# A change to a kernel

A Trainium2 kernel in Tile for eight cores. Each change is traced through the code before it is run; then its result is given, and at the end why.

## The inputs

From the reference program:

~~~python
kernel_name = 'mk_recurrent_d1_jaxref_r8_056844'
~~~

The reference program's inputs, by name, type and shape, before any split over the cores:

~~~text
L0_attn_x: bfloat16 [1, 2048, 128]
L0_attn_Wq: bfloat16 [128, 1024]
L0_attn_Wk: bfloat16 [128, 1024]
L0_attn_Wv: bfloat16 [128, 1024]
L0_attn_Wo: bfloat16 [1024, 128]
L0_attn_W_feat: bfloat16 [64, 128]
L0_ffn_Wr1: bfloat16 [128, 32]
L0_ffn_br1: bfloat16 [32]
L0_ffn_Wr2: bfloat16 [32, 8]
L0_ffn_br2: bfloat16 [8]
L0_ffn_Ws1: bfloat16 [128, 512]
L0_ffn_bs1: bfloat16 [512]
L0_ffn_Ws2: bfloat16 [512, 128]
L0_ffn_bs2: bfloat16 [128]
L0_ffn_We1: bfloat16 [8, 128, 512]
L0_ffn_be1: bfloat16 [8, 512]
L0_ffn_We2: bfloat16 [8, 512, 128]
L0_ffn_be2: bfloat16 [8, 128]
~~~

## The kernel

This version passes the check below.

~~~python
import ml_dtypes
import numpy as np
import concourse.bass as bass
import concourse.tile as tile
from concourse import mybir
F32 = mybir.dt.float32
BF16 = mybir.dt.bfloat16
ACT = mybir.ActivationFunctionType
ALU = mybir.AluOpType
AX = mybir.AxisListType
C8 = ("core_a", "core_b", "hbm")
def input_shard_spec():
    return {
        "L0_attn_x": (None, C8, None),
        "L0_attn_Wq": (None, C8),
        "L0_attn_Wk": (None, C8),
        "L0_attn_Wv": (None, C8),
    }
SCHEDULE = """
R0.b0 K0.b1 LX.A R0c.V K1.b2 K0c.V Q0.b0 K1c.V R1.b1 V0.b2 K0s.V A0 R1c.V V0c.V Q0c.V B0 R2.b2 R2c.V
K2.b1 V1.b0 K1s.G Ra.V A0x.A K2c.V B0x.A Q1.b2 H0 Q0s.G Rb.V Q1c.V V1c.V A1 C0 H0e.A P2.G Q3.b1 Rx.A
Rc.V K3.b2 A1x.A Q3c.V Q1s.G Q3s.G V3.b0 H1 B1 C0x.A Rd.V K3c.V H1e.A C1 H2 Re.V K3s.G S00.b2 B1x.A
Q2.b1 V3c.V Rf.V H2e.V C1x.A V2.b0 H3 S00m.V V2c.V H3e.A C3 K2s.G Ry.A Q2c.V C3x.A Rg.V B3 H4 S11.b2
H4e.V S01.b1 Q2s.V S01m.V S10.b0 H5 S10m.V S11m.V Rh.V A2 B3x.A C2 H5e.A H6 H6e.V Y01.b1 Y01d.V
Y10.b0 P6.G A2x.A S31.b2 Ri.V C2x.A Y10d.V H7 Y01r.V Rj.V Y10r.V S31m.V H7e.A Y01u.V A3 A3x.A Y10u.V
B2 H8 P5.G Y11.b2 H8e.V Y00.b1 R3.b0 Y11d.V Y11r.V Y00d.V B2x.A H9 H9e.A P4.G P1.G Y11u.V Y00r.V F1
S30.b2 H10 R3c.V Y00u.V F5 H10e.V LS.A S20.b1 H11 S30m.V P7.G H11e.A P3.G G8.b0 S20m.V F1x.A G8a.V
G0.b2 H12 T0.b1 G0a.V S21.b0 F7 H12e.A F5x.A H13 G1.b2 T0c.V Y20.b1 H13e.A S21m.V H14 G1a.V F3 F7x.A
Y20d.V Y20r.V H14e.A Y21.b0 Y20u.V F3x.A Y30.b2 Y21d.V Y30d.V F2 Y21r.V Y31.b1 F6 Y30r.V Y21u.V
T2.b0 Y30u.V Y31d.V F2x.A Y31r.V T1.b2 Y31u.V T1c.V F4 T3.b1 T2c.A G3.b0 T3c.A XX G2.b2 G7.b1 G3a.V
G2a.V G7a.V F6x.A G5.b0 F4x.A G6.b2 G5a.V G6a.V G4.b1 G4a.V W0.b0 g0.A g1.A W1.b2 m0.V m1.V a0.V
END.V
"""
class InOrder:
    def __init__(self, tc, eng):
        self.tc, self.eng = tc, eng
    def __getattr__(self, name):
        fn = getattr(self.eng, name)
        def call(*args, **kwargs):
            return self.tc.keep_in_program_order(fn(*args, **kwargs))
        return call
def kernel(tc, ins, outs):
    nc = tc.nc
    pe, act_e, dve, pool = (InOrder(tc, e) for e in (nc.tensor, nc.scalar, nc.vector, nc.gpsimd))
    out = outs[0]
    x_in = ins["L0_attn_x"]
    groups = [list(range(8))]
    HD, NF, P, D = 64, 128, 128, 128
    V1 = HD + 1
    NC = 16
    zrow = nc.inline_tensor(np.zeros((1, 9, 512), ml_dtypes.bfloat16), name="zero_row")
    with tc.sbuf_pool(name="const", bufs=1) as cp, \
         tc.sbuf_pool(name="work", bufs=1) as wp, \
         tc.psum_pool(name="psum", bufs=1) as pp:
        def big(name="big"):
            return pp.tile([P, 2, 512], F32, name=name, tag="big", bufs=2)
        def small(shape, dt=F32, tag="b0"):
            return pp.tile(shape, dt, name=tag, tag=tag, bufs=1)
        xt = cp.tile([P, 2, D], BF16, name="xt")
        wq = cp.tile([P, P], BF16, name="wq")
        wk = cp.tile([P, P], BF16, name="wk")
        wv = cp.tile([P, P], BF16, name="wv")
        wf = cp.tile([P, NF], BF16, name="wf")
        w1 = cp.tile([P, 9, 512], BF16, name="w1")
        wl = cp.tile([P, 9, 512], BF16, name="wl")
        w1f = cp.tile([P, 9, 512], BF16, name="w1f")
        w2 = cp.tile([P, 9, 4, D], BF16, name="w2")
        wr1 = cp.tile([P, 32], BF16, name="wr1")
        br1b = cp.tile([32, 1], BF16, name="br1b")
        wr2b = cp.tile([33, 8], BF16, name="wr2b")
        b2 = cp.tile([9, D], BF16, name="b2")
        wo = cp.tile([P, 8, D], BF16, name="wo")
        We1 = ins["L0_ffn_We1"].rearrange("e c i -> c e i")
        We2 = ins["L0_ffn_We2"].rearrange("e (p j) c -> p e j c", j=4)
        def bcast(ap2d):
            return ap2d.broadcast_to([P] + list(ap2d.shape[1:]))
        Ws1 = ins["L0_ffn_Ws1"].rearrange("c (o i) -> c o i", o=1)
        def load_w1(eng, lo, hi):
            src = Ws1 if lo == 8 else We1[:, lo:hi, :]
            eng.dma_start(out=w1[1:P, lo:hi, :], in_=src[1:P])
            eng.dma_start(out=wl[1:P, lo:hi, :], in_=src[0:1].broadcast_to([P - 1, hi - lo, 512]))
        nc.sync.dma_start(out=xt[:], in_=x_in[0].rearrange("(p t) d -> p t d", t=2))
        load_w1(nc.scalar, 8, 9)
        nc.sync.dma_start(out=wl[0:1, :, :], in_=zrow[:, :, :])
        nc.sync.dma_start(out=w1[0:1, 8, :], in_=ins["L0_ffn_bs1"].rearrange("(o i) -> o i", o=1))
        nc.sync.dma_start(out=w1[0:1, 0:8, :], in_=ins["L0_ffn_be1"].rearrange("(o e) i -> o e i", o=1))
        load_w1(nc.sync, 0, 1)
        nc.sync.dma_start(out=wk[:], in_=ins["L0_attn_Wk"][:, :])
        nc.sync.dma_start(out=wq[:], in_=ins["L0_attn_Wq"][:, :])
        nc.sync.dma_start(out=wf[0:64, :], in_=ins["L0_attn_W_feat"][:, :])
        nc.sync.dma_start(out=wf[64:128, :], in_=ins["L0_attn_W_feat"][:, :])
        nc.sync.dma_start(out=wv[:], in_=ins["L0_attn_Wv"][:, :])
        nc.sync.dma_start(out=wr1[:], in_=ins["L0_ffn_Wr1"][:, :])
        nc.sync.dma_start(out=wr2b[0:32, :], in_=ins["L0_ffn_Wr2"][:, :])
        nc.sync.dma_start(out=wr2b[32:33, :], in_=ins["L0_ffn_br2"].rearrange("(o e) -> o e", o=1))
        nc.sync.dma_start(out=br1b[:], in_=ins["L0_ffn_br1"].rearrange("(p o) -> p o", o=1))
        nc.sync.dma_start(out=b2[0:8, :], in_=ins["L0_ffn_be2"][:, :])
        nc.sync.dma_start(out=b2[8:9, :], in_=ins["L0_ffn_bs2"].rearrange("(o c) -> o c", o=1))
        nc.sync.dma_start(out=w2[:, 8], in_=ins["L0_ffn_Ws2"].rearrange("(p j) c -> p j c", j=4))
        for lo, hi in ((1, 3), (3, 5), (5, 8)):
            load_w1(nc.sync, lo, hi)
        nc.sync.dma_start(out=w2[:, 0:4], in_=We2[:, 0:4])
        nc.sync.dma_start(out=w2[:, 4:8], in_=We2[:, 4:8])
        nc.sync.dma_start(out=wo[:], in_=ins["L0_attn_Wo"].rearrange("(b p) c -> p b c", p=P))
        zz = cp.tile([P, 512], BF16, name="zz")
        dve.memset(zz[:], 0.0)
        warm = big()
        for i in range(8):
            pe.matmul(warm[:, i % 2, :], zz[:, 0:P], zz[:], start=True, stop=True)
        r1 = wp.tile([33, 256], F32, name="r1")
        wt = wp.tile([P, 2, 9], F32, name="wt")
        wtT = wp.tile([9, 256], BF16, name="wtT")
        epst = cp.tile([P, 1], F32, name="epst")
        dve.memset(epst[:], 1e-5)
        neg = cp.tile([P, NF], BF16, name="neg")
        dve.memset(neg[:], -0.5)
        dve.memset(r1[32:33, :], 1.0)
        dve.memset(wt[:, :, 8:9], 1.0)
        wsc = cp.tile([P, 1], F32, name="wsc")
        act_e.activation(wsc[:], epst[:], ACT.Sqrt)
        ones = cp.tile([P, P], F32, name="ones")
        pool.memset(ones[:], 1.0)
        ident = cp.tile([P, P], BF16, name="ident")
        pool.affine_select(out=ident[:], in_=ones[:], compare_op=ALU.is_equal, fill=0.0,
                                base=0, pattern=[[-1, P]], channel_multiplier=1)
        ident_f = cp.tile([P, P], F32, name="ident_f")
        pool.affine_select(out=ident_f[:], in_=ones[:], compare_op=ALU.is_equal, fill=0.0,
                                base=0, pattern=[[-1, P]], channel_multiplier=1)
        cm = cp.tile([P, 4, P], F32, name="cm")
        for i in range(4):
            pool.affine_select(out=cm[:, i, :], in_=ones[:], compare_op=ALU.is_ge, fill=0.0,
                                    base=0, pattern=[[1, P]], channel_multiplier=-1)
        vaug = wp.tile([P, NC, 2, V1], BF16, name="vaug")
        pool.memset(vaug[:, :, :, HD:V1], 1.0 / NF)
        def fold(e, eng):
            eng.tensor_tensor(out=w1f[:, e, :], in0=w1[:, e, :], in1=wl[:, e, :], op=ALU.subtract)
        fold(8, pool)
        xnT = wp.tile([P, 256], BF16, name="xnT")
        xnF = wp.tile([P, 256], BF16, name="xnF")
        xlT = wp.tile([P, 256], BF16, name="xlT")
        xh = wp.tile([P, 2, D], BF16, name="xh")
        xn = wp.tile([P, 2, D], F32, name="xn")
        xl = wp.tile([P, 2, D], BF16, name="xl")
        st = wp.tile([P, 2, 6], F32, name="st")
        mv = wp.tile([P, 2, 2], F32, name="mv")
        rs = wp.tile([P, 2, 1], F32, name="rs")
        for t in range(2):
            dve.bn_stats(out=st[:, t, :], in_=xt[:, t, :])
            dve.bn_aggr(out=mv[:, t, :], in_=st[:, t, :])
        act_e.activation(rs[:], mv[:, :, 1:2], ACT.Sqrt, bias=epst[:])
        dve.reciprocal(rs[:], rs[:])
        tp = small([P, 2, P], BF16)
        for t in range(2):
            dve.tensor_scalar(out=xh[:, t, :], in0=xt[:, t, :], scalar1=mv[:, t, 0:1], scalar2=rs[:, t, :],
                                    op0=ALU.subtract, op1=ALU.mult)
            pe.transpose(tp[:, t, :], xh[:, t, :], ident[:])
        act_e.copy(xnT[:].rearrange("c (p t) -> c t p", t=2), tp[:])
        dve.tensor_copy(xnF[:], xnT[:])
        dve.memset(xnF[0:1, :], 1.0)
        fold(0, dve)
        XA = [wp.tile([P, 8, P], BF16, name=f"XA{u}") for u in range(2)]
        with tc.collective(replica_groups=groups, shared_outs=[x[:] for x in XA], sems=2) as cc:
            incs = [cc.remote_dma_broadcast_einops(XA[u][:], xnT[:, u * P:(u + 1) * P], remote_sem=cc.sems[u], repeat="R p f -> S p R f") for u in range(2)]
            for u in range(2):
                cc.wait_inc(cc.sems[u], incs[u], acquire=[XA[u][:]])
        for t in range(2):
            dve.tensor_scalar(out=xn[:, t, :], in0=xt[:, t, :], scalar1=mv[:, t, 0:1], scalar2=rs[:, t, :],
                                    op0=ALU.subtract, op1=ALU.mult)
        dve.tensor_tensor(out=xl[:], in0=xn[:], in1=xh[:], op=ALU.subtract)
        br1f = cp.tile([32, 1], F32, name="br1f")
        pool.tensor_copy(br1f[:], br1b[:])
        wr2f = cp.tile([33, 8], F32, name="wr2f")
        pool.tensor_copy(wr2f[:], wr2b[:])
        facc = wp.tile([P, 2, D], F32, name="facc")
        acts = {}
        tiles = {}
        def ffn1(e):
            ps = tiles["F", e] = big()
            psv = ps[:].rearrange("p a (b n) -> p (a b) n", b=2)
            for j in range(4):
                pe.matmul(psv[:, j, :], w1f[:, e, :].rearrange("p (m j) -> p j m", j=4)[:, j, :], xnF[:], start=True, stop=True)
        def ffn1_act(e):
            ps = tiles.pop(("F", e))
            act = acts[e] = wp.tile([P, 4, 256], BF16, name=f"act{e}")
            act_e.activation(act[:], ps[:].rearrange("p a (b n) -> p (a b) n", b=2), ACT.Silu)
        def ffn2(e, bank):
            act = acts[e]
            po = tiles["G", e] = small([P, 2, D], tag=bank)
            for t in range(2):
                if e == 8:
                    pe.matmul(po[:, t, :], wtT[:, t * P:(t + 1) * P], b2[:], start=True, stop=False)
                for j in range(4):
                    pe.matmul(po[:, t, :], act[:, j, t::2], w2[:, e, j, :], start=(e != 8 and j == 0), stop=(j == 3))
        def ffn2_acc(e):
            po = tiles.pop(("G", e))
            if e == 8:
                dve.tensor_copy(facc[:], po[:])
                return
            for t in range(2):
                dve.scalar_tensor_tensor(out=facc[:, t, :], in0=po[:, t, :], scalar=wt[:, t, e:e + 1], in1=facc[:, t, :], op0=ALU.mult, op1=ALU.add)
        warm = small([P, 256], tag="b1")
        for i in range(6):
            pe.matmul(warm[:], xnT[:, 0:P], xnT[:], start=True, stop=True)
        for e in (8, 0):
            ffn1(e)
            ffn1_act(e)
        def rt(nm, n=8):
            return wp.tile([P, 2, n], F32, name=nm)
        L, m8, dd, ex, pg, ge, us = (rt(n) for n in ("L", "m8", "dd", "ex", "pg", "ge", "us"))
        sm, ss = rt("sm", 1), rt("ss", 1)
        b8 = [P, 2, 8]
        def router(step, bank):
            def pst(shape, dt=F32):
                tiles["R"] = small(shape, dt, tag=bank)
                return tiles["R"]
            if step == "0":
                ps = pst([P, 2, P], BF16)
                for t in range(2):
                    pe.transpose(ps[:, t, :], xl[:, t, :], ident[:])
            elif step == "0c":
                dve.tensor_copy(xlT[:].rearrange("c (p t) -> c t p", t=2), tiles["R"][:])
            elif step == "1":
                ps = pst([32, 256])
                pe.matmul(ps[:], wr1[:], xnT[:], start=True, stop=False)
                pe.matmul(ps[:], wr1[:], xlT[:], start=False, stop=True)
            elif step == "1c":
                dve.tensor_scalar(out=r1[0:32, :], in0=tiles["R"][:], scalar1=br1f[:], scalar2=0.0, op0=ALU.add, op1=ALU.max)
            elif step == "2":
                lg = pst([P, 2, 8])
                for t in range(2):
                    pe.matmul(lg[:, t, :], r1[:, t::2], wr2f[:], start=True, stop=True)
            elif step == "2c":
                dve.tensor_copy(L[:], tiles["R"][:])
            elif step == "a":
                for t in range(2):
                    dve.max(out=m8[:, t, :], in_=L[:, t, :])
            elif step == "b":
                dve.tensor_tensor(out=dd[:], in0=L[:], in1=m8[:, :, 0:1].broadcast_to(b8), op=ALU.subtract)
                dve.tensor_tensor(out=ge[:], in0=L[:], in1=m8[:, :, 1:2].broadcast_to(b8), op=ALU.is_ge)
            elif step == "x":
                act_e.activation(ex[:], dd[:], ACT.Exp)
            elif step == "c":
                dve.reduce_sum(sm[:], ex[:], axis=AX.X)
            elif step == "d":
                dve.reciprocal(sm[:], sm[:])
            elif step == "e":
                dve.tensor_tensor(out=pg[:], in0=ex[:], in1=sm[:].broadcast_to(b8), op=ALU.mult)
            elif step == "f":
                dve.tensor_tensor(out=pg[:], in0=pg[:], in1=sm[:].broadcast_to(b8), op=ALU.subtract)
            elif step == "y":
                act_e.activation(us[:], pg[:], ACT.Exp, scale=0.5)
            elif step == "g":
                dve.tensor_tensor(out=us[:], in0=us[:], in1=ge[:], op=ALU.mult)
            elif step == "h":
                dve.reduce_sum(ss[:], us[:], axis=AX.X)
            elif step == "i":
                dve.reciprocal(ss[:], ss[:])
            elif step == "j":
                dve.tensor_tensor(out=wt[:, :, 0:8], in0=us[:], in1=ss[:].broadcast_to(b8), op=ALU.mult)
            elif step == "3":
                ps = pst([9, 256])
                for t in range(2):
                    pe.transpose(ps[:, t * P:(t + 1) * P], wt[:, t, :], ident_f[:])
            elif step == "3c":
                dve.tensor_copy(wtT[:], tiles["R"][:])
        def tokens(g):
            return XA[g % 2][:].rearrange("c r s -> c (r s)")[:, (g // 2) * 512:(g // 2 + 1) * 512]
        def chunk(g, i):
            return 8 * (g // 2) + 2 * i + g % 2
        G4 = 4
        kb = wp.tile([P, G4, 512], BF16, name="kb")
        ks = wp.tile([P, G4, 512], BF16, name="ks")
        qb = wp.tile([P, G4, 512], BF16, name="qb")
        qs = wp.tile([P, G4, 512], BF16, name="qs")
        kp = wp.tile([P, G4, 2, 4, NF], BF16, name="kp")
        kpT = wp.tile([P, G4, 2, 512], BF16, name="kpT")
        qpT = wp.tile([P, G4, 2, 512], BF16, name="qpT")
        sc = wp.tile([P, NC, 2, P], BF16, name="sc")
        Pf = wp.tile([P, NC, 2, V1], BF16, name="Pf")
        yb = wp.tile([P, NC, 2, HD], BF16, name="yb")
        YT = wp.tile([P, 8, 256], BF16, name="YT")
        pS = pp.tile([P, 2, V1], F32, name="pS")
        R = [slice(0, 64), slice(64, 128)]
        dn = wp.tile([P, NC, 2, 1], F32, name="dn")
        yall = wp.tile([P, 8, 256], BF16, name="yall")
        gs = wp.tile([P, 2, D], F32, name="gs")
        res = wp.tile([P, 2, D], BF16, name="res")
        pr = wp.tile([P, 2, D], F32, name="pr")
        engines = {"A": act_e, "V": dve, "G": pool}
        def copy(eng, dst, src, scale=None):
            if eng == "A":
                act_e.copy(dst, src) if scale is None else act_e.mul(dst, src, scale)
            elif scale is None:
                engines[eng].tensor_copy(dst, src)
            else:
                engines[eng].tensor_scalar(out=dst, in0=src, scalar1=scale, scalar2=None, op0=ALU.mult)
        def proj(kind, G, what, arg):
            w, b, s = {"K": (wk, kb, ks), "Q": (wq, qb, qs)}[kind]
            if what == "":
                ps = tiles[kind, G] = small([P, 512], tag=arg)
                pe.matmul(ps[:], w[:], tokens(G), start=True, stop=True)
            elif what == "c":
                copy(arg, b[:, G, :], tiles.pop((kind, G))[:])
            else:
                engines[arg].tensor_tensor(out=s[:, G, :], in0=b[:, G, :], in1=b[:, G, :], op=ALU.mult)
        def vproj(G, what, arg):
            if what == "":
                ps = tiles["V", G] = small([P, 4, P], tag=arg)
                for i in range(4):
                    pe.matmul(ps[:, i, :], tokens(G)[:, i * P:(i + 1) * P], wv[:], start=True, stop=True)
            else:
                ps = tiles.pop(("V", G))
                copy(arg, vaug[:, 4 * G:4 * G + 4, :, 0:HD], ps[:].rearrange("p i (a e) -> p i a e", a=2), 1.0 / NF)
        def feat_k(G, what):
            if what == "":
                ps = tiles["A", G] = big()
                psv = ps[:].rearrange("p a (i f) -> p a i f", i=4)
                for i in range(4):
                    tk = slice(i * P, (i + 1) * P)
                    for a in range(2):
                        pe.matmul(psv[:, a, i, :], kb[R[a], G, tk], wf[R[a], :], start=True, stop=False)
                    for a in range(2):
                        pe.matmul(psv[:, a, i, :], ks[R[a], G, tk], neg[R[a], :], start=False, stop=True)
            else:
                act_e.activation(kp[:, G], tiles.pop(("A", G))[:].rearrange("p a (i f) -> p a i f", i=4), ACT.Exp)
        def feat_T(kind, G, what):
            b, s, f = {"B": (kb, ks, kpT), "C": (qb, qs, qpT)}[kind]
            if what == "":
                ps = tiles[kind, G] = big()
                for a in range(2):
                    pe.matmul(ps[:, a, :], wf[R[a], :], b[R[a], G, :], start=True, stop=False)
                for a in range(2):
                    pe.matmul(ps[:, a, :], neg[R[a], :], s[R[a], G, :], start=False, stop=True)
            else:
                act_e.activation(f[:, G], tiles.pop((kind, G))[:], ACT.Exp)
        def scores(G, h, what, arg):
            if what == "":
                ps = tiles["S", G, h] = small([P, 2, 2, P], tag=arg)
                for i in range(2):
                    tk = slice((2 * h + i) * P, (2 * h + i + 1) * P)
                    for a in range(2):
                        pe.matmul(ps[:, i, a, :], kpT[:, G, a, tk], qpT[:, G, a, tk], start=True, stop=True)
            else:
                c = 4 * G + 2 * h
                ps = tiles.pop(("S", G, h))
                dve.tensor_tensor(out=sc[:, c:c + 2], in0=ps[:], in1=cm[:].rearrange("p (i a) k -> p i a k", i=2), op=ALU.mult)
        def chain(c, what, arg):
            if what == "":
                g, i = 2 * (c // 8) + c % 2, c % 8 // 2
                for a in range(2):
                    pe.matmul(pS[:, a, :], kp[:, g, a, i, :], vaug[:, 4 * g + i, a, :], start=(c == 0 and a == 0), stop=True, skip_group_check=True)
            else:
                copy(arg, Pf[:, c + 1], pS[:])
        def yout(G, h, what, arg):
            c0 = 4 * G + 2 * h
            d = dn[:, c0:c0 + 2]
            if what == "":
                ps = tiles["Y", G, h] = small([P, 2, 2, V1], tag=arg)
                for i in range(2):
                    c, q = chunk(G, 2 * h + i), c0 + i
                    tk = slice((2 * h + i) * P, (2 * h + i + 1) * P)
                    for a in range(2):
                        pe.matmul(ps[:, i, a, :], sc[:, q, a, :], vaug[:, q, a, :], start=True, stop=(c == 0))
                        if c > 0:
                            pe.matmul(ps[:, i, a, :], qpT[:, G, a, tk], Pf[:, c, a, :], start=False, stop=True)
            elif what == "d":
                dve.tensor_scalar(out=d, in0=tiles["Y", G, h][:, :, :, HD:V1], scalar1=1e-6, scalar2=None, op0=ALU.add)
            elif what == "r":
                dve.reciprocal(d, d)
            else:
                ps = tiles.pop(("Y", G, h))
                dve.tensor_tensor(out=yb[:, c0:c0 + 2], in0=ps[:, :, :, 0:HD], in1=d.broadcast_to([P, 2, 2, HD]), op=ALU.mult)
        def ytr(G, what, arg):
            if what == "":
                ps = tiles["T", G] = small([P, 4, P], BF16, tag=arg)
                for i in range(4):
                    pe.transpose(ps[:, i, :], yb[:, 4 * G + i].rearrange("p a e -> p (a e)"), ident[:])
            else:
                v, u = G // 2, G % 2
                copy(arg, YT[:, 4 * v:4 * v + 4, u * P:(u + 1) * P], tiles.pop(("T", G))[:])
        def exchange():
            with tc.collective(replica_groups=groups, shared_outs=[yall[:]], sems=1) as cc:
                (recv,) = cc.sems
                inc = cc.remote_dma_broadcast_einops(yall[:], YT[:], remote_sem=recv, rearrange="R P S F -> S P R F")
                cc.wait_inc(recv, inc, acquire=[yall[:]])
        def wout(t, bank):
            pw = tiles["W", t] = small([P, D], tag=bank)
            for hp in range(8):
                pe.matmul(pw[:], yall[:, hp, t::2], wo[:, hp, :], start=(hp == 0), stop=(hp == 7))
        def finish(step, t):
            if step == "g":
                act_e.activation(gs[:, t, :], facc[:, t, :], ACT.Silu)
            elif step == "m":
                dve.tensor_tensor(out=pr[:, t, :], in0=tiles["W", t][:], in1=gs[:, t, :], op=ALU.mult)
            else:
                dve.tensor_tensor(out=res[:, t, :], in0=pr[:, t, :], in1=xt[:, t, :], op=ALU.add)
        for token in SCHEDULE.split():
            name, _, arg = token.partition(".")
            k, rest = name[0], name[1:]
            if name == "XX":
                exchange()
            elif k == "W":
                wout(int(rest), arg)
            elif k in "gma" and rest in ("0", "1"):
                finish(k, int(rest))
            elif k == "L":
                act_e.activation(wsc[:], epst[:], ACT.Exp if rest == "X" else ACT.Silu)
            elif name == "END":
                finish("a", 1)
            elif k in "KQ":
                proj(k, int(rest[0]), rest[1:], arg)
            elif k == "V":
                vproj(int(rest[0]), rest[1:], arg)
            elif k == "A":
                feat_k(int(rest[0]), rest[1:])
            elif k in "BC":
                feat_T(k, int(rest[0]), rest[1:])
            elif k == "S":
                scores(int(rest[0]), int(rest[1]), rest[2:], arg)
            elif k == "H":
                chain(int(rest.rstrip("e")), "e" if rest.endswith("e") else "", arg)
            elif k == "Y":
                yout(int(rest[0]), int(rest[1]), rest[2:], arg)
            elif k == "T":
                ytr(int(rest[0]), rest[1:], arg)
            elif k == "R":
                router(rest, arg)
            elif k == "P":
                fold(int(rest), pool)
            elif k == "F":
                ffn1_act(int(rest[0])) if rest.endswith("x") else ffn1(int(rest))
            elif k == "G":
                ffn2_acc(int(rest[0])) if rest.endswith("a") else ffn2(int(rest), arg)
        every = wp.tile([P, 8, 2 * D], BF16, name="every")
        with tc.collective(replica_groups=groups, shared_outs=[every[:]], sems=1) as cc:
            (recv,) = cc.sems
            inc = cc.remote_dma_broadcast_einops(every[:], res[:].rearrange("p t d -> p (t d)"), remote_sem=recv, repeat="R p f -> S p R f")
            cc.wait_inc(recv, inc, acquire=[every[:]])
        nc.sync.dma_start(out=out[0].rearrange("(r p t) d -> p r (t d)", r=8, t=2), in_=every[:])
~~~

## The check

Each version is built for the chip and then run in the instruction-level simulator with its race detector on. The run must end, and the outputs must be finite and agree with the reference within bounds. A version can fail by a data race, a semaphore race, a deadlock, NaN or inf, wrong values, a read of memory that it has not written, or a refusal by the build. The simulator fills memory that was never written with NaN and refuses most reads of bytes that still belong to an earlier tile. Tile gives a tile its slot at its first write; tiles of one tag take their slots in the order in which the code first writes them, while other ready work may be reordered; a deadlock over slots is found when the kernel is built.

## Change 1, to the kernel above

~~~diff
--- before.py
+++ after.py
@@ -17,14 +17,14 @@
         "L0_attn_Wv": (None, C8),
     }
 SCHEDULE = """
-R0.b0 K0.b1 LX.A R0c.V K1.b2 K0c.V Q0.b0 K1c.V R1.b1 V0.b2 K0s.V A0 R1c.V V0c.V Q0c.V B0 R2.b2 R2c.V
+K0.b1 LX.A K1.b2 R0.b0 R0c.V BR.G P0.G K0c.V Q0.b0 K1c.V R1.b1 V0.b2 K0s.V A0 R1c.V V0c.V Q0c.V B0 R2.b2 R2c.V
 K2.b1 V1.b0 K1s.G Ra.V A0x.A K2c.V B0x.A Q1.b2 H0 Q0s.G Rb.V Q1c.V V1c.V A1 C0 H0e.A P2.G Q3.b1 Rx.A
 Rc.V K3.b2 A1x.A Q3c.V Q1s.G Q3s.G V3.b0 H1 B1 C0x.A Rd.V K3c.V H1e.A C1 H2 Re.V K3s.G S00.b2 B1x.A
 Q2.b1 V3c.V Rf.V H2e.V C1x.A V2.b0 H3 S00m.V V2c.V H3e.A C3 K2s.G Ry.A Q2c.V C3x.A Rg.V B3 H4 S11.b2
 H4e.V S01.b1 Q2s.V S01m.V S10.b0 H5 S10m.V S11m.V Rh.V A2 B3x.A C2 H5e.A H6 H6e.V Y01.b1 Y01d.V
 Y10.b0 P6.G A2x.A S31.b2 Ri.V C2x.A Y10d.V H7 Y01r.V Rj.V Y10r.V S31m.V H7e.A Y01u.V A3 A3x.A Y10u.V
-B2 H8 P5.G Y11.b2 H8e.V Y00.b1 R3.b0 Y11d.V Y11r.V Y00d.V B2x.A H9 H9e.A P4.G P1.G Y11u.V Y00r.V F1
-S30.b2 H10 R3c.V Y00u.V F5 H10e.V LS.A S20.b1 H11 S30m.V P7.G H11e.A P3.G G8.b0 S20m.V F1x.A G8a.V
+B2 H8 P5.G Y11.b2 H8e.V Y00.b1 R3.b0 Y11d.V Y11r.V Y00d.V B2x.A H9 H9e.A P4.G P1.G Y11u.V Y00r.V F0 F1
+S30.b2 H10 R3c.V Y00u.V F5 H10e.V LS.A S20.b1 H11 S30m.V P7.G H11e.A P3.G G8.b0 S20m.V F0x.A F1x.A G8a.V
 G0.b2 H12 T0.b1 G0a.V S21.b0 F7 H12e.A F5x.A H13 G1.b2 T0c.V Y20.b1 H13e.A S21m.V H14 G1a.V F3 F7x.A
 Y20d.V Y20r.V H14e.A Y21.b0 Y20u.V F3x.A Y30.b2 Y21d.V Y30d.V F2 Y21r.V Y31.b1 F6 Y30r.V Y21u.V
 T2.b0 Y30u.V Y31d.V F2x.A Y31r.V T1.b2 Y31u.V T1c.V F4 T3.b1 T2c.A G3.b0 T3c.A XX G2.b2 G7.b1 G3a.V
@@ -57,6 +57,7 @@
         def small(shape, dt=F32, tag="b0"):
             return pp.tile(shape, dt, name=tag, tag=tag, bufs=1)
         xt = cp.tile([P, 2, D], BF16, name="xt")
+        xs = [cp.tile([P, D], BF16, name=f"xs{t}") for t in range(2)]
         wq = cp.tile([P, P], BF16, name="wq")
         wk = cp.tile([P, P], BF16, name="wk")
         wv = cp.tile([P, P], BF16, name="wv")
@@ -79,21 +80,22 @@
             src = Ws1 if lo == 8 else We1[:, lo:hi, :]
             eng.dma_start(out=w1[1:P, lo:hi, :], in_=src[1:P])
             eng.dma_start(out=wl[1:P, lo:hi, :], in_=src[0:1].broadcast_to([P - 1, hi - lo, 512]))
-        nc.sync.dma_start(out=xt[:], in_=x_in[0].rearrange("(p t) d -> p t d", t=2))
-        load_w1(nc.scalar, 8, 9)
-        nc.sync.dma_start(out=wl[0:1, :, :], in_=zrow[:, :, :])
+        nc.sync.dma_start(out=xs[0][:], in_=x_in[0, 0:P, :])
+        nc.scalar.dma_start(out=xs[1][:], in_=x_in[0, P:2 * P, :])
+        load_w1(nc.sync, 8, 9)
         nc.sync.dma_start(out=w1[0:1, 8, :], in_=ins["L0_ffn_bs1"].rearrange("(o i) -> o i", o=1))
+        nc.sync.dma_start(out=wk[:], in_=ins["L0_attn_Wk"][:, :])
+        nc.sync.dma_start(out=wf[0:64, :], in_=ins["L0_attn_W_feat"][:, :])
+        nc.sync.dma_start(out=wf[64:128, :], in_=ins["L0_attn_W_feat"][:, :])
+        nc.sync.dma_start(out=wq[:], in_=ins["L0_attn_Wq"][:, :])
+        nc.sync.dma_start(out=wv[:], in_=ins["L0_attn_Wv"][:, :])
+        nc.sync.dma_start(out=wr1[:], in_=ins["L0_ffn_Wr1"][:, :])
+        nc.sync.dma_start(out=br1b[:], in_=ins["L0_ffn_br1"].rearrange("(p o) -> p o", o=1))
+        nc.sync.dma_start(out=wr2b[0:32, :], in_=ins["L0_ffn_Wr2"][:, :])
+        nc.sync.dma_start(out=wr2b[32:33, :], in_=ins["L0_ffn_br2"].rearrange("(o e) -> o e", o=1))
+        nc.sync.dma_start(out=wl[0:1, 0:8, :], in_=zrow[:, 0:8, :])
         nc.sync.dma_start(out=w1[0:1, 0:8, :], in_=ins["L0_ffn_be1"].rearrange("(o e) i -> o e i", o=1))
         load_w1(nc.sync, 0, 1)
-        nc.sync.dma_start(out=wk[:], in_=ins["L0_attn_Wk"][:, :])
-        nc.sync.dma_start(out=wq[:], in_=ins["L0_attn_Wq"][:, :])
-        nc.sync.dma_start(out=wf[0:64, :], in_=ins["L0_attn_W_feat"][:, :])
-        nc.sync.dma_start(out=wf[64:128, :], in_=ins["L0_attn_W_feat"][:, :])
-        nc.sync.dma_start(out=wv[:], in_=ins["L0_attn_Wv"][:, :])
-        nc.sync.dma_start(out=wr1[:], in_=ins["L0_ffn_Wr1"][:, :])
-        nc.sync.dma_start(out=wr2b[0:32, :], in_=ins["L0_ffn_Wr2"][:, :])
-        nc.sync.dma_start(out=wr2b[32:33, :], in_=ins["L0_ffn_br2"].rearrange("(o e) -> o e", o=1))
-        nc.sync.dma_start(out=br1b[:], in_=ins["L0_ffn_br1"].rearrange("(p o) -> p o", o=1))
         nc.sync.dma_start(out=b2[0:8, :], in_=ins["L0_ffn_be2"][:, :])
         nc.sync.dma_start(out=b2[8:9, :], in_=ins["L0_ffn_bs2"].rearrange("(o c) -> o c", o=1))
         nc.sync.dma_start(out=w2[:, 8], in_=ins["L0_ffn_Ws2"].rearrange("(p j) c -> p j c", j=4))
@@ -101,11 +103,12 @@
             load_w1(nc.sync, lo, hi)
         nc.sync.dma_start(out=w2[:, 0:4], in_=We2[:, 0:4])
         nc.sync.dma_start(out=w2[:, 4:8], in_=We2[:, 4:8])
+        nc.sync.dma_start(out=xt[:], in_=x_in[0].rearrange("(p t) d -> p t d", t=2))
         nc.sync.dma_start(out=wo[:], in_=ins["L0_attn_Wo"].rearrange("(b p) c -> p b c", p=P))
         zz = cp.tile([P, 512], BF16, name="zz")
         dve.memset(zz[:], 0.0)
         warm = big()
-        for i in range(8):
+        for i in range(6):
             pe.matmul(warm[:, i % 2, :], zz[:, 0:P], zz[:], start=True, stop=True)
         r1 = wp.tile([33, 256], F32, name="r1")
         wt = wp.tile([P, 2, 9], F32, name="wt")
@@ -117,7 +120,12 @@
         dve.memset(r1[32:33, :], 1.0)
         dve.memset(wt[:, :, 8:9], 1.0)
         wsc = cp.tile([P, 1], F32, name="wsc")
-        act_e.activation(wsc[:], epst[:], ACT.Sqrt)
+        act_e.activation(wsc[:], epst[:], ACT.Silu)
+        row = cp.tile([P, 2], F32, name="row")
+        dve.memset(row[:, 0:1], 1.0)
+        dve.memset(row[0:1, 0:1], 0.0)
+        dve.memset(row[:, 1:2], 0.0)
+        dve.memset(row[0:1, 1:2], 1.0)
         ones = cp.tile([P, P], F32, name="ones")
         pool.memset(ones[:], 1.0)
         ident = cp.tile([P, P], BF16, name="ident")
@@ -134,43 +142,45 @@
         pool.memset(vaug[:, :, :, HD:V1], 1.0 / NF)
         def fold(e, eng):
             eng.tensor_tensor(out=w1f[:, e, :], in0=w1[:, e, :], in1=wl[:, e, :], op=ALU.subtract)
-        fold(8, pool)
+        pool.memset(wl[0:1, 8, :], 0.0)
+        mhalf = cp.tile([P, 1], F32, name="mhalf")
+        pool.memset(mhalf[:], -0.5)
         xnT = wp.tile([P, 256], BF16, name="xnT")
         xnF = wp.tile([P, 256], BF16, name="xnF")
         xlT = wp.tile([P, 256], BF16, name="xlT")
-        xh = wp.tile([P, 2, D], BF16, name="xh")
-        xn = wp.tile([P, 2, D], F32, name="xn")
         xl = wp.tile([P, 2, D], BF16, name="xl")
-        st = wp.tile([P, 2, 6], F32, name="st")
-        mv = wp.tile([P, 2, 2], F32, name="mv")
-        rs = wp.tile([P, 2, 1], F32, name="rs")
+        tps = []
+        lns = []
         for t in range(2):
-            dve.bn_stats(out=st[:, t, :], in_=xt[:, t, :])
-            dve.bn_aggr(out=mv[:, t, :], in_=st[:, t, :])
-        act_e.activation(rs[:], mv[:, :, 1:2], ACT.Sqrt, bias=epst[:])
-        dve.reciprocal(rs[:], rs[:])
-        tp = small([P, 2, P], BF16)
+            xh = wp.tile([P, D], BF16, name=f"xh{t}")
+            st = wp.tile([P, 6], F32, name=f"st{t}")
+            mv = wp.tile([P, 2], F32, name=f"mv{t}")
+            rs = wp.tile([P, 1], F32, name=f"rs{t}")
+            lns.append((xh, st, mv, rs))
+        for t, (xh, st, mv, rs) in enumerate(lns):
+            dve.bn_stats(out=st[:], in_=xs[t][:])
+            dve.bn_aggr(out=mv[:], in_=st[:])
+            pool.tensor_scalar(out=rs[:], in0=mv[:, 1:2], scalar1=1e-5, scalar2=None, op0=ALU.add)
+            pool.tensor_tensor(out=rs[:], in0=rs[:], in1=mhalf[:], op=ALU.pow)
+        for t, (xh, st, mv, rs) in enumerate(lns):
+            dve.tensor_scalar(out=xh[:], in0=xs[t][:], scalar1=mv[:, 0:1], scalar2=rs[:], op0=ALU.subtract, op1=ALU.mult)
+            tps.append(small([P, P], BF16, tag=f"b{t}"))
+            pe.transpose(tps[t][:], xh[:], ident[:])
+            act_e.copy(xnT[:, t * P:(t + 1) * P], tps[t][:])
         for t in range(2):
-            dve.tensor_scalar(out=xh[:, t, :], in0=xt[:, t, :], scalar1=mv[:, t, 0:1], scalar2=rs[:, t, :],
-                                    op0=ALU.subtract, op1=ALU.mult)
-            pe.transpose(tp[:, t, :], xh[:, t, :], ident[:])
-        act_e.copy(xnT[:].rearrange("c (p t) -> c t p", t=2), tp[:])
-        dve.tensor_copy(xnF[:], xnT[:])
-        dve.memset(xnF[0:1, :], 1.0)
-        fold(0, dve)
+            act_e.activation(xnF[:, t * P:(t + 1) * P], tps[t][:], ACT.Identity, scale=row[:, 0:1], bias=row[:, 1:2])
+        fold(8, dve)
         XA = [wp.tile([P, 8, P], BF16, name=f"XA{u}") for u in range(2)]
         with tc.collective(replica_groups=groups, shared_outs=[x[:] for x in XA], sems=2) as cc:
             incs = [cc.remote_dma_broadcast_einops(XA[u][:], xnT[:, u * P:(u + 1) * P], remote_sem=cc.sems[u], repeat="R p f -> S p R f") for u in range(2)]
             for u in range(2):
                 cc.wait_inc(cc.sems[u], incs[u], acquire=[XA[u][:]])
-        for t in range(2):
-            dve.tensor_scalar(out=xn[:, t, :], in0=xt[:, t, :], scalar1=mv[:, t, 0:1], scalar2=rs[:, t, :],
-                                    op0=ALU.subtract, op1=ALU.mult)
-        dve.tensor_tensor(out=xl[:], in0=xn[:], in1=xh[:], op=ALU.subtract)
+        for t, (xh, st, mv, rs) in enumerate(lns):
+            xn = wp.tile([P, D], F32, name=f"xn{t}")
+            dve.tensor_scalar(out=xn[:], in0=xs[t][:], scalar1=mv[:, 0:1], scalar2=rs[:], op0=ALU.subtract, op1=ALU.mult)
+            dve.tensor_tensor(out=xl[:, t, :], in0=xn[:], in1=xh[:], op=ALU.subtract)
         br1f = cp.tile([32, 1], F32, name="br1f")
-        pool.tensor_copy(br1f[:], br1b[:])
         wr2f = cp.tile([33, 8], F32, name="wr2f")
-        pool.tensor_copy(wr2f[:], wr2b[:])
         facc = wp.tile([P, 2, D], F32, name="facc")
         acts = {}
         tiles = {}
@@ -198,12 +208,11 @@
                 return
             for t in range(2):
                 dve.scalar_tensor_tensor(out=facc[:, t, :], in0=po[:, t, :], scalar=wt[:, t, e:e + 1], in1=facc[:, t, :], op0=ALU.mult, op1=ALU.add)
-        warm = small([P, 256], tag="b1")
+        warm = small([P, 256], tag="b2")
         for i in range(6):
-            pe.matmul(warm[:], xnT[:, 0:P], xnT[:], start=True, stop=True)
-        for e in (8, 0):
-            ffn1(e)
-            ffn1_act(e)
+            pe.matmul(warm[:, 0:P], xnT[:, 0:P], xnT[:, 0:P], start=True, stop=True)
+        ffn1(8)
+        ffn1_act(8)
         def rt(nm, n=8):
             return wp.tile([P, 2, n], F32, name=nm)
         L, m8, dd, ex, pg, ge, us = (rt(n) for n in ("L", "m8", "dd", "ex", "pg", "ge", "us"))
@@ -218,7 +227,7 @@
                 for t in range(2):
                     pe.transpose(ps[:, t, :], xl[:, t, :], ident[:])
             elif step == "0c":
-                dve.tensor_copy(xlT[:].rearrange("c (p t) -> c t p", t=2), tiles["R"][:])
+                dve.tensor_copy(xlT[:].rearrange("c (t p) -> c t p", t=2), tiles["R"][:])
             elif step == "1":
                 ps = pst([32, 256])
                 pe.matmul(ps[:], wr1[:], xnT[:], start=True, stop=False)
@@ -407,6 +416,9 @@
                 act_e.activation(wsc[:], epst[:], ACT.Exp if rest == "X" else ACT.Silu)
             elif name == "END":
                 finish("a", 1)
+            elif name == "BR":
+                pool.tensor_copy(br1f[:], br1b[:])
+                pool.tensor_copy(wr2f[:], wr2b[:])
             elif k in "KQ":
                 proj(k, int(rest[0]), rest[1:], arg)
             elif k == "V":
~~~

### Trace

1. The hunks, in order.
 - SCHEDULE: R0 moves behind K0 and K1; BR.G and P0.G are new; F0 goes in front of F1, and F0x.A in front of F1x.A.
 - New SBUF tiles xs0 and xs1, each [128,128] BF16.
 - DMA list: xs on two queues, xt loaded late, the zero row of wl cut to experts 0 to 7.
 - The first warm loop falls from 8 to 6 matmuls on tag big.
 - The dummy activation becomes Silu, and a [128,2] scale/bias tile row appears.
 - Layer norm: per-half tiles, Pool add and pow, transposes into tags b0 and b1, xnF made by ScalarE, fold(8) on VectorE.
 - xl is built from per-half xn tiles; the br1f and wr2f copies move into BR.
 - The second warm tile moves from b1 to b2; only expert 8 runs ffn1 before the schedule.
 - R0c uses "c (t p) -> c t p".
 - The dispatcher gains BR.

2. Token layout. Before, `xt` held token 2p+t at [p, t], and the copy into xnT put column 2p+t in token order. Now `xs[t]` holds token 128t+p, and `xnT[:, t * P:(t + 1) * P]` gets columns 128t+p. Token 0 is column 0, token 129 is column 129 (t=1, p=1), and token 255 is column 255 in both versions. For xlT, the rearrange "c (t p)" gives column 128t+p, so it agrees with xnT inside R1. Later readers use `r1[:, t::2]`, `act[:, j, t::2]` and `yall[:, hp, t::2]`, which pick token 2p+t, and `finish` adds `xt[:, t, :]`, still loaded as "(p t)". The layouts agree.

3. Are all bytes of w1 and wl written before each fold? For expert 8, rows 1..127 come from `load_w1(nc.sync, 8, 9)`, w1 row 0 from bs1, and wl row 0 from `pool.memset(wl[0:1, 8, :], 0.0)`. For experts 0 to 7, wl row 0 comes from `zrow[:, 0:8, :]` and w1 row 0 from be1. Expert 0 rows 1..127 come from load_w1(0,1), and P0.G folds it long before F0. Closed.

4. Is xnF the same? Row 0 has scale 0 and bias 1, so a finite input gives 1. Rows 1..127 have scale 1 and bias 0, so they return the bf16 value. The tile `row` is fully written by four memsets starting at partition 0. ScalarE may read bf16 PSUM at an aligned address, and the scale and bias as [128,1] operands are what the Trainium skill's ScalarE page allows. Closed.

5. Pool operands: `pool.tensor_scalar` and `pool.tensor_tensor` with `ALU.pow` touch rs, mv and mhalf, all SBUF, so the bar on Pool reading PSUM is not met. mhalf is memset to -0.5, and (var + 1e-5)^-0.5 is the wanted value. The Trainium skill does not say whether pow is accepted on that engine; this remains a small unknown.

6. BR: br1f and wr2f are now written at the BR.G token. The readers are R1c and R2, both later in the schedule. br1b and wr2b have their DMAs. No unwritten read follows.

7. Tags b0 to b2 at the start. The uses are tps0 on b0, tps1 on b1, warm on b2, then K0.b1, K1.b2, R0.b0, Q0.b0, R1.b1, V0.b2. K0 needs tps1's two ScalarE reads, which come earlier on ScalarE and wait on nothing from the schedule. K1 follows warm, which has only PE accessors. R0 needs tps0's reads. Q0 needs R0c. VectorE runs R0c, K0c, K1c, while PE runs K0, K1, R0, Q0, R1, V0. R1.b1 waits for K0c, and K0c waits only for K0 and R0c. V0.b2 waits for K1c. No cycle here.

8. Tag big has `bufs=2`. Users around the beginning are warm, F8, A0 and B0. F8's activation is emitted straight after ffn1(8), so A0 can take a slot freed by warm and B0 the one freed by F8. Closed.

9. Tag big in the later part. The emission order is A3, A3x, B2, B2x.A, then `F0 F1`, `S30.b2 H10`, `F5`, `LS.A`, `S20.b1 H11`, `H11e.A`, `G8.b0`, `F0x.A F1x.A`. By B2x.A, all earlier big tiles have readers emitted. F0 takes one slot and F1 the other. Who frees a slot for F5? The reader of F0 is `ffn1_act(0)`, token F0x.A, and the reader of F1 is F1x.A. So F5's first matmul must wait for F0x or F1x.

10. Can F0x run before F5? Compute engines are wrapped: `pe, act_e, dve, pool = (InOrder(tc, e) ...)`, and each call goes through `keep_in_program_order`. Its body is not printed; its name and use fix program order on each engine.
 - PE order: F0, F1, S30, H10, F5, S20, H11, G8.
 - ScalarE order: H9e, LS, H11e, F0x, F1x.
 - H11e is `copy(arg, Pf[:, c + 1], pS[:])` with c = 11. It reads pS as H11's matmuls leave it, so it waits for H11 on PE.

11. Following the waits: F5 waits for a big slot, hence for F0x or F1x. Both stand behind H11e on ScalarE. H11e waits for H11. H11 stands behind F5 on PE. This closes a cycle: F5, F0x, H11e, H11, F5.

12. Might the earlier version have had the same cycle, showing a wrong count? There, F1 and F5 were the only two big tiles after B2, so F5 took the slot left by A3 or B2, whose readers A3x.A and B2x.A are emitted before H9e.A. The third tile, F7, came after H11, G8 and G0 on PE and waited for F1x, which follows H11e with H11 already ahead of F7. That order has no cycle. Adding F0 in front without moving F0x ahead of H11e makes F5 the third live tile. The count agrees with the passing code.

13. Could F5 borrow other space? `big` always asks for tag "big" with two bufs, and a slot is given at first write; small tiles use b0 to b2 and pS is its own tile. No alternative slot exists. Slots of one tag are also given in code order, so no later big tile changes this.

14. Remaining places. ffn2(0) reads acts[0], set by F0x before G0.b2. The warm matmuls read xnT[:, 0:P], written by the first half's copy. xt is loaded before finish reads it through a tracked dependency. The SBUF growth is small, a few [128,128] BF16 tiles and narrow columns, so no sum is needed. None of these fails.

15. Weighing: the cycle on tag big follows from the two-slot limit and the in-order engine streams, and it holds on every schedule. The only rival is a refusal of Pool pow, which nothing here supports. The forecast is that building the kernel finds a deadlock over the slots of big at F5.

Verdict before the run: it deadlocks (chance of passing: 4 in 100).

### Result

The version deadlocked.

~~~text
concourse.bass_interp.DeadlockException: Deadlock detected!
Tile big_618 (needed by I-619, InstMatmult from kernel.py::40) is waiting for a slot of tag 'big' (without tag= or offset=, a tile's tag is its name) of pool 'psum' (bufs=2); all of that tag's slots are held by big_599, big_604.
If the tiles on a line above must be live at the same time, raise bufs= for their tag or give some of them another tag.
Core 0, ins I-620, InstMatmult from kernel.py::40 deadlocked waiting for instruction I-619, InstMatmult from kernel.py::40 to start in instruction I-620
Core 0, ins I-621, InstMatmult from kernel.py::40 deadlocked waiting for instruction I-620, InstMatmult from kernel.py::40 to start in instruction I-621
~~~

## Trying a fix

Step 11 found it: the message's big_618 is F5's tile, first written by I-619 through the wrapper call at line 40, and big_599 and big_604 are F0's and F1's. A repair must put F0x.A ahead of both F5 and H11e.A.

~~~diff
--- before.py
+++ after.py
@@ -25,5 +25,5 @@
 Y10.b0 P6.G A2x.A S31.b2 Ri.V C2x.A Y10d.V H7 Y01r.V Rj.V Y10r.V S31m.V H7e.A Y01u.V A3 A3x.A Y10u.V
 B2 H8 P5.G Y11.b2 H8e.V Y00.b1 R3.b0 Y11d.V Y11r.V Y00d.V B2x.A H9 H9e.A P4.G P1.G Y11u.V Y00r.V F0 F1
-S30.b2 H10 R3c.V Y00u.V F5 H10e.V LS.A S20.b1 H11 S30m.V P7.G H11e.A P3.G G8.b0 S20m.V F0x.A F1x.A G8a.V
+S30.b2 H10 R3c.V Y00u.V LS.A F0x.A F5 H10e.V S20.b1 H11 S30m.V P7.G H11e.A P3.G G8.b0 S20m.V F1x.A G8a.V
 G0.b2 H12 T0.b1 G0a.V S21.b0 F7 H12e.A F5x.A H13 G1.b2 T0c.V Y20.b1 H13e.A S21m.V H14 G1a.V F3 F7x.A
 Y20d.V Y20r.V H14e.A Y21.b0 Y20u.V F3x.A Y30.b2 Y21d.V Y30d.V F2 Y21r.V Y31.b1 F6 Y30r.V Y21u.V
~~~

F0x.A now needs only F0 and earlier ScalarE work, H9e included, and H9 precedes F5 on PE. F5 therefore gets F0's slot, and H11 and H11e.A can follow. F7 takes F1's slot after F1x.A, which needs nothing behind F7; F3, F2, F6 and F4 also follow their readers. The patch adds no tile. The remaining risk is a fault hidden behind the build's deadlock, such as a refusal of Pool pow or a value error in the new layer norm. Chance of passing: 87 in 100.

The patched version passed the check.

The run confirms that no wait cycle, race or wrong value is left for the check, in a simulator and not on a chip. The patch cures the fault and keeps the change. It gives up the pairing of `F0x.A` with `F1x.A`: `H11e.A` now stands behind F0's Silu. Moving `LS.A` as well only keeps it ahead of `F0x.A`; no run shows it necessary. The sentence before the patch that a repair must put `F0x.A` ahead of both `F5` and `H11e.A` asks too much: `F5` is on another engine, so only the order against `H11e.A` on ScalarE counts, and putting both tokens just after `F5` looks possible, untried. Moving `F5` behind `H11` on PE would also break this cycle, untried as well.

## Why change 1 failed

With both slots held, a tile of `tag="big", bufs=2` needs the reader of one of the two tiles that hold them, and at least one such reader must not stand, on its in-order engine, behind anything that waits for work after the new tile's first write. The limit is in `big` and the order in `InOrder`. Before the change `for e in (8, 0)` ran `ffn1` and `ffn1_act` together ahead of the schedule, so F5 was only the second `big` tile after B2.

On a chip. The build stops while the instructions are being ordered, so no program exists and nothing reaches a chip.

The trace in hindsight. The forecast was right. Steps 9 to 11 decided it.

Step 12 is false in "F1 and F5 were the only two big tiles after B2": F7, F3, F2, F6 and F4 follow too, seven in all. Its conclusion stands, because F1 and F5 were the only two written before H11e.

Step 10 rested on the unprinted body of `keep_in_program_order`; the message shows I-621 waiting for I-620 to start, which supports it for TensorE. Step 5's doubt about Pool `pow` is settled for the check: the patched version changes one line of the schedule, keeps both Pool instructions and passed. The layout, fold and b0 to b2 steps concern lines that it keeps, and no second fault showed.

To carry over. When a schedule change adds a tile to a two-slot tag whose readers stand on one in-order engine in the order of the tiles' first writes, find for each tile the reader of the tile two places earlier, and check that nothing ahead of that reader on its engine waits for work behind the new tile's first write.
